# A change to a kernel

A Trainium2 kernel in raw Bass. Each change is traced through the code before it is run; then its result is given, and at the end why.

## The inputs

The reference program's inputs, by name, type and shape:

~~~text
L0_attn_a_x: float32 [4, 512, 256]
L0_attn_a_Wq: float32 [256, 1280]
L0_attn_a_Wdkv: float32 [256, 64]
L0_attn_a_Wkr: float32 [256, 64]
L0_attn_a_Wukv: float32 [64, 512]
L0_attn_a_Wo: float32 [256, 256]
L0_attn_b_residual: float32 [2, 256, 256]
L0_attn_b_W_in: float32 [256, 1344]
L0_attn_b_conv_w: float32 [768, 4]
L0_attn_b_conv_b: float32 [768]
L0_attn_b_A_log: float32 [64]
L0_attn_b_D: float32 [64]
L0_attn_b_dt_bias: float32 [64]
L0_attn_b_norm_w: float32 [512]
L0_attn_b_W_out: float32 [512, 256]
L0_attn_b_mup_vector: float32 [1344]
L0_ffn_W1: float32 [8, 256, 512]
L0_ffn_b1: float32 [8, 512]
L0_ffn_W2: float32 [8, 512, 512]
L0_ffn_b2: float32 [8, 512]
L0_ffn_W3: float32 [8, 512, 256]
L0_ffn_b3: float32 [8, 256]
L0_ffn_Wg: float32 [256, 8]
L0_ffn_bg: float32 [8]
~~~

## The kernel

This version passes the check below. Parts that the changes do not touch are left out, as marked.

~~~python
from contextlib import ExitStack
import numpy as np
import concourse.bass as bass
from concourse import mybir
F32 = mybir.dt.float32
F16 = mybir.dt.float16
BF16 = mybir.dt.bfloat16
I32 = mybir.dt.int32
ALU = mybir.AluOpType
ACT = mybir.ActivationFunctionType
AX = mybir.AxisListType
ds = bass.ds
P = 128
B, S, D = 4, 512, 256
NT = B * S // P
TB = S // P
KD = D // P
EPS = 1e-5
NH, DH, DR, LAT = 16, 16, 64, 64
# ... lines 20 to 33 left out
    def sb(self, name, shape, dt=F32):
        return self.ctx.enter_context(self.nc.sbuf_tensor(f"{self.stage}_{name}", shape, dt))
# ... lines 36 to 44 left out
    def sem(self, name):
        self.sems.append(self.ctx.enter_context(self.nc.semaphore(f"{self.stage}_{name}")))
        return self.sems[-1]
# ... lines 48 to 60 left out
def wait_alone(eng, sem, value, passed):
    eng.wait_ge(sem, value)
    eng.sem_inc(passed, 1)
class Chain:
    def __init__(self, eng, sem, passed=None):
        self.eng, self.sem, self.passed, self.base, self.n = eng, sem, passed, 0, 0
    def __call__(self, ins):
# ... lines 68 to 71 left out
        else:
            wait_alone(self.eng, self.sem, self.base + self.n, self.passed)
# ... lines 74 to 80 left out
class SplitWeights:
# ... lines 82 to 91 left out
    def scalar(self, act, g):
        for i in self.split_at(g):
            act.wait_ge(self.loaded[i], 16)
            act.activation(whole(self.parts[i][1]), whole(self.staged[i]), ACT.Copy).then_inc(self.high_ready, 1)
# ... lines 96 to 102 left out
def layer_norm_stage(nc, stage, X, XN, XTh, XTl, identf, make_alongside=None):
    G = NT // TB
    with ExitStack() as ctx:
# ... lines 106 to 113 left out
        bank = t.banks()
# ... lines 115 to 122 left out
        def _(dve):
            link = Chain(dve, ordered)
            for g in range(G + 1):
                if g < G:
# ... lines 127 to 132 left out
                    dve.tensor_scalar(mv[:, :, 1], mv[:, :, 1], EPS, None, ALU.add).then_inc(var_ready, 1)
# ... lines 134 to 150 left out
        def _(act):
            for g in range(G + 1):
# ... lines 153 to 155 left out
                if g:
                    for k in range(KD):
                        act.wait_ge(xpose_ready, (g - 1) * KD + k + 1)
                        act.activation(XTh[:, k, tok(g - 1)], bank[(g - 1) % 2 * KD + k][:, :], ACT.Copy).then_inc(high_ready, 1)
# ... lines 160 to 179 left out
def constants_stage(nc, x, cos, sin, X, identf, identb, upper_neg, cosT, sinT):
    with ExitStack() as ctx:
# ... lines 182 to 185 left out
        def _(sp):
            sp.dma_start(X[:, :, :], x.rearrange("b (t p) d -> p (b t) d", p=P)).then_inc(loaded, 16)
            sp.dma_start(cosT[:, :], cos).then_inc(loaded, 16)
            sp.dma_start(sinT[:, :], sin).then_inc(loaded, 16)
            sp.wait_ge(loaded, 48)
        @block.gpsimd
        def _(pool):
            pool.memset(identf[:, :], 0.0).then_inc(cleared, 1)
            pool.memset(upper_neg[:, :], 0.0).then_inc(cleared, 1)
            pool.wait_ge(cleared, 2)
            pool.affine_select(out=identf[:, :], in_=identf[:, :], compare_op=ALU.not_equal, fill=1.0, base=0,
                               pattern=[[-1, P]], channel_multiplier=1).then_inc(made, 1)
            pool.affine_select(out=upper_neg[:, :], in_=upper_neg[:, :], compare_op=ALU.is_ge, fill=-1e30, base=0,
                               pattern=[[-1, P]], channel_multiplier=1).then_inc(made, 1)
            pool.wait_ge(made, 2)
# ... lines 201 to 207 stand in the diff
    with ExitStack() as ctx:
        t = Tensors(nc, ctx, "att")
# ... lines 210 to 215 stand in the diff
        v = t.sb("v", [P, 2, TB, NH, 2, DH + 1], F16)
        vh, vl = v[:, :, :, :, 0, :], v[:, :, :, :, 1, :]
        both = t.sb("both", [P, TB, DH])
        prob = t.sb("prob", [P, 2, 10 * P])
        pth, ptl = t.sb("pth", [P, 2, 10 * P], F16), t.sb("ptl", [P, 2, 10 * P], F16)
        nmax = t.sb("nmax", [P, 2, TB])
        rinv = t.sb("rinv", [P, TB])
        O = t.sb("O", [P, 2, TB, D])
        oTh, oTl = t.sb("oTh", [P, KD, S], F16), t.sb("oTl", [P, KD, S], F16)
        zeros = t.sb("zeros", [1, D])
        piece, halves = t.sb("piece", [P, 2, PIECE]), t.sb("halves", [P, 2, 2, PIECE], F16)
        bank = t.banks()
        sem = t.sem
        first_ready, second_ready = sem("first_ready"), sem("second_ready")
# ... lines 230 to 235 stand in the diff
        out_ready, inverted, out_copied = sem("out_ready"), sem("inverted"), sem("out_copied")
        passed, zeros_made, rows_cleared, ones_made = sem("passed"), sem("zeros_made"), sem("rows_cleared"), sem("ones_made")
        piece_in, piece_out = [[sem(f"piece_{what}{i}") for i in range(2)] for what in ("in", "out")]
        nope_out, nope_in = {n: sem(f"{n}_out") for n in ("qn", "kn")}, [sem(f"nope_in{i}") for i in range(2)]
        piece_high, piece_low = sem("piece_high"), sem("piece_low")
# ... lines 241 to 244 left out
        START = [("qn", 0), ("lat", 0), ("kn", 0), ("kr", 0), ("pair", 0), ("pair", 1), ("v", 0)]
        def job_at(g):
            b, h = divmod(g, NH)
            if h % 2 == 0:
                pr = g // 2 + 2
                return ("pair", pr) if pr < NPR else None
            name = {1: "oT", 3: "op", 5: "lat", 7: "qn", 9: "kn", 11: "kr", 13: "v"}.get(h)
            n = b - 1 if h < 5 else b + 1
# ... lines 253 to 259 stand in the diff
            if job in nth_second:
                eng.wait_ge(second_drained, nth_second[job] + 1)
        def moved_by(pr):
            return 16 * 4 * (pr // 2 + 1)
        HALF_IN = 16 * 7
        @block.sync
        def _(sp):
            sp.wait_ge(zeros_made, 1)
            sp.dma_start(xn_rows[0:1, :], zeros[:, :]).then_inc(rows_cleared, 16)
            def load(n):
                e, q = divmod(n, PIECES)
                sp.dma_start(piece[:, n % 2, :], ffn_w[e, q, :, :]).then_inc(piece_in[n % 2], 16)
# ... lines 272 to 276 left out
            def put_nope(job):
# ... lines 278 to 281 left out
                for x, part in enumerate((qnh, qnl) if what == "qn" else (knh, knl)):
                    sp.dma_start(nope[what == "kn", x, :, :].rearrange("(t p) n -> p t n", p=P), part[:, :, :]).then_inc(nope_out[what], 16)
            def get_nope(job, half):
                what, b = job
                heads = slice(half * NH // 2, (half + 1) * NH // 2)
                if b:
                    sp.wait_ge(score_ready, 3 * (b * NH - NH // 2 * (1 - half)))
                sp.wait_ge(nope_out[what], 32 * (b + 1))
                for r, x in enumerate((0, 0, 1) if what == "qn" else (0, 1, 0)):
                    rows = slice(DR + r * DH, DR + (r + 1) * DH)
                    to = Q[rows, heads, 1, :] if what == "qn" else KB[rows, heads, :]
                    sp.dma_start(to, nope[what == "kn", x, half * P:(half + 1) * P, :].rearrange("(h d) n -> d h n", d=DH)
                                 ).then_inc(nope_in[half], 16)
            def get_keys(b, half):
# ... lines 296 to 301 stand in the diff
                    sp.wait_ge(score_ready, 3 * (2 * pr + 2 - NH))
                sp.wait_ge(rope_high, turn["pair", pr] + 1)
                for x in range(2):
                    rows = slice(x * DR, (x + 1) * DR)
                    sp.dma_start(Q[0:DR, 2 * p + x, :, :], pair[rows, pr % 2, 0, :].unsqueeze(1).broadcast_to([DR, 2, S])
                                 ).then_inc(moved[pr % 2], 16)
                sp.wait_ge(rope_low, turn["pair", pr] + 1)
                for x in range(2):
                    rows = slice(x * DR, (x + 1) * DR)
                    sp.dma_start(Q[DR:2 * DR, 2 * p + x, 0, :], pair[rows, pr % 2, 1, :]).then_inc(moved[pr % 2], 16)
# ... lines 312 to 319 stand in the diff
            assemble(1)
            for g in range(NG):
# ... lines 322 to 327 stand in the diff
                    get_nope(("kn", b), 1)
                    get_keys(b, 1)
                if b + 1 < B:
                    if h == 9:
                        put_nope(("qn", b + 1))
# ... lines 333 to 347 left out
        def _(pe):
            def project(out, wh, wl, at, width, b):
                tok = slice(b * S, (b + 1) * S)
                for k in range(KD):
                    ins = product3(pe, out, (wh[:, k, at:at + width], wl[:, k, at:at + width]), (XTh[:, k, tok], XTl[:, k, tok]),
                                   k == 0, k == KD - 1)
                return ins
# ... lines 355 to 370 left out
            def keys(x):
                return product3(pe, bank[x][:, :], (wuh[:, x * P:(x + 1) * P], wul[:, x * P:(x + 1) * P]),
                                (ckh[:, :], ckl[:, :]), True, True)
            def wait_inputs(job):
                what, n = job
                if what in ("kn", "v"):
                    wait_drained(pe, ("lat", n))
                if what == "oT":
                    pe.wait_ge(out_copied, (n + 1) * NH)
                if what == "op":
                    wait_drained(pe, ("oT", n))
            def first_half(job):
                if job is None:
                    return
                what, n = job
# ... lines 386 to 391 stand in the diff
                    ins = project(bank[0][:, :], wxh, wxl, KR_AT, P, n)
                elif what == "lat":
                    ins = project(bank[0][0:LAT, :], wxh, wxl, LAT_AT, LAT, n)
                elif what == "qn":
                    ins = project(bank[0][:, :], wxh, wxl, QN_AT, P, n)
                elif what == "kn":
                    ins = keys(0)
                elif what == "v":
                    ins = values(0)
                elif what == "oT":
                    ins = turn_output(n, 0)
                else:
# ... lines 404 to 418 stand in the diff
                elif what == "kn":
                    ins = keys(1)
                elif what == "v":
                    ins = values(1)
                elif what == "oT":
# ... lines 424 to 427 left out
            def scores(g, u):
                b, h = divmod(g, NH)
                if u == 0 and g % 2 == 0:
                    pe.wait_ge(moved[g // 2 % 2], moved_by(g // 2))
                    pe.wait_ge(rope_high, turn["kr", b] + 1)
                    pe.wait_ge(nope_in[h // (NH // 2)], HALF_IN * (b + 1))
# ... lines 434 to 494 left out
        def _(act):
# ... lines 496 to 501 left out
                                         bias=nmax[:, g % 2, i:i + 1])
                ins.then_inc(prob_ready, 1)
            def high_probs(g, c):
                at, n = chunks[c]
                act.wait_ge(pT_ready, 3 * g + c + 1)
# ... lines 507 to 512 stand in the diff
                    act.wait_ge(first_ready, nth[job] + 1)
                else:
                    act.wait_ge(second_ready, nth_second[job] + 1)
                if what in ("qn", "kn") and n:
                    act.wait_ge(nope_out[what], 32 * n)
                if what == "lat":
                    act.activation(ckh[:, :], bank[0][0:LAT, :], ACT.Copy).then_inc(lat_high, 1)
                elif what == "qn":
                    act.activation(qnh[:, x, :], bank[x][:, :], ACT.Copy).then_inc(qn_high, 1)
                elif what == "kn":
                    act.activation(knh[:, x, :], bank[x][:, :], ACT.Copy, scale=ATT_SCALE).then_inc(kn_high, 1)
                elif what == "v":
                    act.activation(vh[:, n % 2, 2 * x:2 * x + 2, :, 0:DH],
                                   bank[x][:, :].rearrange("p (i h d) -> p i h d", i=2, d=DH), ACT.Copy).then_inc(v_high, 1)
                else:
                    act.activation(oTh[:, x, :], bank[x][:, :], ACT.Copy).then_inc(oT_high, 1)
            def high_rope(job):
# ... lines 530 to 533 left out
                act.wait_ge(summed, r + 1)
# ... lines 535 to 566 left out
        def _(dve):
            dve.memset(zeros[:, :], 0.0).then_inc(zeros_made, 1)
            dve.memset(vh[:, :, :, :, DH:DH + 1], 1.0).then_inc(ones_made, 1)
            dve.memset(vl[:, :, :, :, DH:DH + 1], 0.0).then_inc(ones_made, 1)
# ... lines 571 to 582 left out
            def outputs(g):
                at = g % 2 * 2 * P
                return bank[7][:, at:at + TB * 2 * (DH + 1)].rearrange("p (i x d) -> p i x d", x=2, d=DH + 1)
            def invert_sums(g):
                dve.wait_ge(out_ready, g + 1)
                dve.reciprocal(rinv[:, :].unsqueeze(2), outputs(g)[:, :, 0, DH:DH + 1]).then_inc(inverted, 1)
                dve.tensor_copy(both[:, :, :], outputs(g)[:, :, 1, 0:DH]).then_inc(inverted, 1)
                dve.wait_ge(inverted, 3 * g + 2)
                dve.tensor_tensor(both[:, :, :], outputs(g)[:, :, 0, 0:DH], both[:, :, :], ALU.add).then_inc(inverted, 1)
            def normalise(g):
                b, h = divmod(g, NH)
                dve.wait_ge(inverted, 3 * g + 3)
                dve.tensor_tensor(O[:, b % 2, :, h * DH:(h + 1) * DH], both[:, :, :],
# ... lines 596 to 605 stand in the diff
                if what in ("pair", "kr"):
                    r, table = turn[job], sinT if x else cosT
                    if r >= 2:
                        dve.wait_ge(summed, r - 1)
                    to = turned[:, r % 2, x, :]
# ... lines 611 to 617 stand in the diff
                elif what == "lat":
                    dve.wait_ge(lat_high, n + 1)
                    ins = dve.tensor_tensor(ckl[:, :], bank[0][0:LAT, :], ckh[:, :], ALU.subtract)
                elif what == "qn":
                    dve.wait_ge(qn_high, 2 * n + x + 1)
                    ins = dve.tensor_tensor(qnl[:, x, :], bank[x][:, :], qnh[:, x, :], ALU.subtract)
                elif what == "kn":
# ... lines 625 to 627 left out
                elif what == "v":
                    dve.wait_ge(v_high, 2 * n + x + 1)
                    tiles = slice(2 * x, 2 * x + 2)
                    ins = dve.tensor_tensor(vl[:, n % 2, tiles, :, 0:DH], bank[x][:, :].rearrange("p (i h d) -> p i h d", i=2, d=DH),
# ... lines 632 to 635 left out
                ins.then_inc(second_drained if x else first_drained, 1)
# ... lines 637 to 664 left out
                    drain(job, x)
        @block.gpsimd
        def _(pool):
            def sum_rope(job):
                what, n = job
# ... lines 670 to 679 stand in the diff
                if what not in ("pair", "kr"):
                    return
                r = turn[job]
                wait_alone(pool, rope_high, r + 1, passed)
                if what == "kr":
                    if n:
                        for half in range(2):
                            wait_alone(pool, nope_in[half], HALF_IN * n, passed)
                    ins = pool.tensor_tensor(krl[:, :], rope[0:DR, r % 2, :], KA[0:DR, n % 2, :], ALU.subtract)
                else:
                    ins = pool.tensor_tensor(pair[:, n % 2, 1, :], rope[:, r % 2, :], pair[:, n % 2, 0, :], ALU.subtract)
                ins.then_inc(rope_low, 1)
            def high_piece(n):
                wait_alone(pool, piece_in[n % 2], 16 * (n // 2 + 1), passed)
                if n >= 2:
                    wait_alone(pool, piece_out[n % 2], 16 * (n // 2), passed)
                pool.tensor_copy(halves[:, n % 2, 0, :], piece[:, n % 2, :]).then_inc(piece_high, 1)
            def low_piece(n):
                wait_alone(pool, piece_high, n + 1, passed)
# ... lines 699 to 711 left out
def ffn_stage(nc, stage, ins, X, split_w, xn_rows, y_rows, row_moves, c, out):
    G, C = NT // TB, NSLOT * ST // P
    PAIR = TOPK * NT
    identf = c["identf"]
    with ExitStack() as ctx:
        t = Tensors(nc, ctx, stage)
        sb, sem = t.sb, t.sem
# ... lines 719 to 730 left out
        XTh, XTl = (t.at(n, [P, 2, KD, S], F16, second + i * 2 * KD * S * 2) for i, n in enumerate(("XTh", "XTl")))
# ... lines 732 to 739 left out
        tile_start, before, ones = sb("tile_start", [P, NSLOT]), sb("before", [P, P], BF16), sb("ones", [P, P], BF16)
# ... lines 741 to 743 left out
        mask, both = sb("mask", two), sb("both", grid, BF16)
# ... lines 745 to 756 left out
        bank = t.banks()
        loaded, biases = sem("loaded"), sem("biases")
        weights = [sem(f"weights{e}") for e in range(NE)]
# ... lines 760 to 788 left out
        def _(sp):
            sp.dma_start(wg[:, :, :], ins["L0_ffn_Wg"].rearrange("(k p) n -> p k n", p=P)).then_inc(loaded, 16)
            sp.dma_start(bg[:, :], ins["L0_ffn_bg"].unsqueeze(0).broadcast_to([P, NE])).then_inc(loaded, 16)
            def expert(e):
                sp.dma_start(W[:, e * 2 * WCOLS:(e + 1) * 2 * WCOLS], split_w[e, :, :]).then_inc(weights[e], 16)
# ... lines 794 to 801 left out
            sp.dma_start(b3b[:, :, :], ins["L0_ffn_b3"].unsqueeze(0).broadcast_to([P, NE, D])).then_inc(biases, 16)
# ... lines 803 to 807 left out
            for e in range(NE):
                sp.wait_ge(weights[e], 16)
# ... lines 810 to 864 left out
        def _(pe):
            def turn(g):
# ... lines 867 to 931 left out
            def layer3(j):
# ... lines 933 to 935 left out
                for a in range(2):
                    for k in range(KH):
                        rows = slice(a * P, (a + 1) * P)
# ... lines 939 to 954 left out
        def _(act):
# ... lines 956 to 960 left out
            def copy_turned(g):
                if g >= 2:
                    act.wait_ge(logits_ready, g - 1)
                for k in range(KD):
                    act.wait_ge(xpose_ready, g * KD + k + 1)
                    act.activation(XTh[:, g % 2, k, :], bank[g % 2 * KD + k][:, :], ACT.Copy).then_inc(xt_high, 1)
            act.wait_ge(loaded, 32)
            act.activation(wgh[:, :, :], wg[:, :, :], ACT.Copy).then_inc(wg_high, 1)
# ... lines 969 to 988 left out
            def high_in(j):
                act.wait_ge(xT_ready, j + 1)
                act.activation(xTh[:, :, :].rearrange("p k n -> p (k n)"), bank[0][:, :], ACT.Copy).then_inc(xT_high, 1)
# ... lines 992 to 1003 left out
            if out is not None:
                for g in range(G):
                    act.wait_ge(added, (g + 1) * TOPK * TB)
                    act.dma_start(group_rows(out.rearrange("b s d -> (b s) d"), g),
                                  X[:, g * TB:(g + 1) * TB, :]).then_inc(stored, 16)
                act.wait_ge(stored, 16 * G)
        @block.vector
        def _(dve):
            link = Chain(dve, ordered)
            def statistics(g):
# ... lines 1014 to 1020 left out
                dve.tensor_scalar(mv[:, tiles_of, 1], mv[:, tiles_of, 1], EPS, None, ALU.add).then_inc(var_ready, 1)
# ... lines 1022 to 1066 left out
            dve.tensor_tensor(both[:, :, :], mask[:, 0, :, :], mask[:, 1, :, :], ALU.add).then_inc(both_ready, 1)
# ... lines 1068 to 1106 left out
            dve.tensor_tensor(to_rows[:, :], second_f[:, :], place_f[:, :], ALU.add).then_inc(to_ready, 1)
# ... lines 1108 to 1127 left out
            def finish(j, par):
# ... lines 1129 to 1131 left out
                dve.tensor_tensor(y[:, par, :, :], bank[5][:, :].rearrange("p (a d) -> p a d", a=2),
                                  b3b[:, ds(e, 1), :].broadcast_to([P, 2, D]), ALU.add).then_inc(y_ready, 1)
# ... lines 1134 to 1146 left out
            for g in range(G):
                for k in range(TOPK):
# ... lines 1149 to 1152 left out
                    for n in range(TB):
                        dve.scalar_tensor_tensor(X[:, g * TB + n, :], back[:, i % 4, n, :], gate[:, k, g * TB + n:g * TB + n + 1],
                                                 X[:, g * TB + n, :], ALU.mult, ALU.add).then_inc(added, 1)
SH, SP_, SS, SK = 64, 8, 128, 4
CH = 64
SD = SH * SP_
CONV = SD + 2 * SS
CB = CONV // P
PROJ = SD + CONV + SH
XB = SD // P
LOG_TERMS = 8
UNSCALE = 2.0 ** -14
class SsmWeights:
    def __init__(self, t, ins, scratch, wih, wil, conv_w, conv_b, dt_bias, neg_a, d_col):
        self.ins, self.wih, self.wil, self.conv_w, self.conv_b = ins, wih, wil, conv_w, conv_b
# ... lines 1168 to 1173 left out
    def sync(self, sp):
        ins, loaded = self.ins, self.loaded
# ... lines 1176 to 1178 left out
        for half in range(2):
            rows = slice(half * SH, (half + 1) * SH)
            sp.dma_start(self.a_log[rows, :], col("A_log")).then_inc(loaded, 16)
            sp.dma_start(self.dt_bias[rows, :], col("dt_bias")).then_inc(loaded, 16)
# ... lines 1183 to 1198 left out
    def scalar(self, act, g):
        if g == 3:
            act.wait_ge(self.scaled, 1)
            act.activation(self.wih[:, :, :], self.w, ACT.Copy).then_inc(self.high_split, 1)
# ... lines 1203 to 1207 left out
def ssm_out_weights_stage(nc, ins, wo, ident8, picks, select, eps, windows):
    with ExitStack() as ctx:
# ... lines 1210 to 1218 left out
        def _(sp):
            sp.dma_start(wo[:, :, :], ins["L0_attn_b_W_out"].rearrange("(k p) n -> p k n", p=P)).then_inc(loaded, 16)
# ... lines 1221 to 1255 left out
def ssm_project_stage(nc, XTh, XTl, weights, outs, identf):
# ... lines 1257 to 1262 left out
    with ExitStack() as ctx:
        t = Tensors(nc, ctx, "proj")
        sb, sem = t.sb, t.sem
# ... lines 1266 to 1278 left out
        bank = t.banks()
# ... lines 1280 to 1285 left out
        def _(pe):
# ... lines 1287 to 1298 left out
            def project(b):
                tok = ds(b * S, S)
                def conv_block(n):
                    c = ORDER[n]
                    pe.wait_ge(s["tapped"], b * CB + n + 1)
                    for k in range(KD):
                        w = slice(SD + c * P, SD + (c + 1) * P)
                        ins = product3(pe, conv_bank(n)[:, :], (wih[:, k, w], wil[:, k, w]), (XTh[:, k, tok], XTl[:, k, tok]),
                                       k == 0, k == KD - 1)
                    ins.then_inc(s["conv_psum"], 1)
                def gate(c):
                    pe.wait_ge(s["z_done"], b * XB + c + 1)
                    for k in range(KD):
                        w = slice(c * P, (c + 1) * P)
                        ins = product3(pe, bank[3 + c % 2][:, :], (wih[:, k, w], wil[:, k, w]), (XTh[:, k, tok], XTl[:, k, tok]),
                                       k == 0, k == KD - 1)
                    ins.then_inc(s["z_psum"], 1)
                conv_block(0)
                conv_block(1)
                def turn_b():
                    pe.wait_ge(s["silu"], b * CB + 4)
                    pe.wait_ge(s["g_done"], b + 1)
                    for i in range(TB):
                        ins = pe.transpose(bank[7][:, i * P:(i + 1) * P], bc[:, i * P:(i + 1) * P], identf[:, :])
                    ins.then_inc(s["b_psum"], 1)
                def multiply_g():
                    pe.wait_ge(s["silu"], b * CB + 5)
                    pe.wait_ge(s["b_done"], b + 1)
                    for i in range(TB):
                        one = slice(i * P, (i + 1) * P)
                        ins = pe.matmul(bank[7][:, one], bc[:, one], CT[:, ds(b * TB + i, 1), :].rearrange("p a n -> p (a n)"),
                                        start=True, stop=True)
                    ins.then_inc(s["g_psum"], 1)
                for c in range(XB):
                    conv_block(c + 2)
                    gate(c)
                    if c == 1:
                        turn_b()
                    if c == 2:
                        multiply_g()
                pe.wait_ge(s["silu"], b * CB + CB + 3)
                for i in range(TB):
                    pe.wait_ge(s["xt_done"], b * TB + i + 1)
                    for c in range(XB):
                        ins = pe.transpose(bank[5 + i % 2][:, c * P:(c + 1) * P], xc[:, c, i * P:(i + 1) * P], identf[:, :])
                    ins.then_inc(s["xt_psum"], 1)
            def turn(rows, bks, chunks):
# ... lines 1346 to 1361 left out
            pe.wait_ge(s["turned"], 3 * PAIRS)
# ... lines 1363 to 1367 left out
            pe.wait_ge(s["turned"], 5 * PAIRS)
# ... lines 1369 to 1371 left out
        def _(act):
# ... lines 1373 to 1381 left out
            def turned(out, bks, first, chunks):
                for r in range(PAIRS):
                    act.wait_ge(s["turn_psum"], first + r + 1)
                    act.activation(out(r), bank[bks[r]][:, 0:chunks * P].rearrange("p (i b h) -> p b i h", i=chunks, b=2),
                                   ACT.Copy).then_inc(s["turned"], 1)
            def project(b):
                tile = lambda a, i: a[:, ds(b * TB + i, 1), :].rearrange("p a n -> p (a n)")
                def first_tap(n):
# ... lines 1390 to 1392 left out
                    act.activation(taps[:, n % 3, :], bank[n % 3][:, :], ACT.Copy, scale=conv_w[:, c, SK - 1:SK]).then_inc(s["copied"], 1)
# ... lines 1394 to 1413 left out
                for n in range(CB):
# ... lines 1415 to 1419 left out
                    if n == 1:
                        act.wait_ge(s["b_psum"], b + 1)
                        act.activation(Bt[:, ds(b * TB, TB), :].rearrange("p i n -> p (i n)"), bank[7][:, :], ACT.Copy).then_inc(s["b_done"], 1)
                    if n == 2:
                        act.wait_ge(s["g_psum"], b + 1)
                        for par in range(2):
                            rows = slice(par * CH, (par + 1) * CH)
# ... lines 1427 to 1430 left out
                for i in range(TB):
                    act.wait_ge(s["xt_psum"], b * TB + i + 1)
                    act.activation(tile(dtx, i), bank[5 + i % 2][:, :], ACT.Copy).then_inc(s["xt_done"], 1)
# ... lines 1434 to 1438 left out
            for r in range(PAIRS):
                act.wait_ge(s["turn_psum"], PAIRS + r + 1)
                act.activation(Ftok[:, r * S:(r + 1) * S], bank[(7, 0)[r]][:, :], ACT.Copy).then_inc(s["turned"], 1)
# ... lines 1442 to 1447 left out
        def _(dve):
# ... lines 1449 to 1468 left out
            def softplus():
# ... lines 1470 to 1484 left out
                dve.scalar_tensor_tensor(dT, poly, 2.0, u, ALU.mult, ALU.add).then_inc(s["dt_done"], 1)
            def decays():
# ... lines 1487 to 1490 left out
                dve.tensor_tensor_scan(FT[:, :, :].rearrange("p r n -> p (r n)"), dA, starts, 0.0, ALU.mult, ALU.add).then_inc(s["ft_done"], 1)
# ... lines 1492 to 1510 left out
        def _(pool):
# ... lines 1512 to 1515 left out
            wait_alone(pool, s["da_done"], 1, s["passed"])
# ... lines 1517 to 1525 left out
            wait_alone(pool, s["turned"], 5 * PAIRS, s["passed"])
            with pool.Fori(0, NT) as n:
                wait_alone(pool, s["xt_done"], n + 3, s["passed"])
# ... lines 1529 to 1532 left out
        def _(sp):
            for part, (src, done) in enumerate(((hi16, "hi_done"), (lo16, "lo_done"))):
                sp.wait_ge(s[done], 1)
# ... lines 1536 to 1544 left out
def ssm_heads_stage(nc, X, inputs, weights):
    zs, skip, dtx, Bt, G, CT, FT, Etok, dec, piece = inputs
    wo, ident8, picks, select, eps, windows = weights
# ... lines 1548 to 1553 left out
    with ExitStack() as ctx:
        t = Tensors(nc, ctx, "ssm")
        sb, sem = t.sb, t.sem
# ... lines 1557 to 1562 left out
        bank = t.banks(4)
# ... lines 1564 to 1566 left out
        decay_psum, decay_kept, inter_psum, inter_read, mixed = (sem(n) for n in ("decay_psum", "decay_kept", "inter_psum",
# ... lines 1568 to 1570 left out
        ones_done, sum_cleared, passed = sem("ones_done"), sem("sum_cleared"), sem("passed")
# ... lines 1572 to 1585 left out
        def _(pe):
# ... lines 1587 to 1603 left out
            def multiply(p):
# ... lines 1605 to 1610 left out
                for x in range(2):
                    j = 2 * jj + x
                    at, out_rows = AT - j % 4 * SP_, slice(j // 4 * GROUP, (j // 4 + 1) * GROUP)
                    for i in range(TB):
                        for par in range(2):
                            rows = rows_of(par)
# ... lines 1617 to 1645 left out
            def project(b, half):
                pe.wait_ge(gated, b * XB + XB)
                third_free() if half == 0 else fourth_free()
                for i in range(2):
                    at = (2 * half + i) * P
                    for c in range(XB):
                        ins = pe.matmul(bank[2 + half][:, i * D:(i + 1) * D], skip[:, b * XB + c, at:at + P], wo[:, c, :],
                                        start=c == 0, stop=c == XB - 1)
                ins.then_inc(out_psum, 1)
# ... lines 1655 to 1674 left out
        def _(act):
            def window(p):
# ... lines 1677 to 1679 left out
                act.activation(windows[:, p % WINDOWS, :, :, AT:AT + SP_].rearrange("p x i d -> p i x d"),
                               dtx[:, b * TB:(b + 1) * TB, m * 2 * SP_:(m + 1) * 2 * SP_].rearrange("p i (x d) -> p i x d", x=2),
                               ACT.Copy).then_inc(window_done, 1)
            def keep_decay(b, q):
                n = b * XB + q
                act.wait_ge(decay_psum, n + 1)
                if n:
                    act.wait_ge(mixed, n)
                act.activation(carried[:, :], bank[2][:, CH:], ACT.Copy).then_inc(decay_kept, 1)
# ... lines 1689 to 1711 left out
        def _(dve):
            dve.memset(ones[:, :], 1.0).then_inc(ones_done, 1)
            dve.memset(ssum[:, :], 0.0).then_inc(sum_cleared, 1)
            def scan(p):
# ... lines 1716 to 1718 left out
                dve.tensor_tensor_scan(flat(L[:, p % RING, :, :, :]), bank[p % 2][:, :], ident8[:, :], 0.0, ALU.mult,
                                       ALU.add).then_inc(scan_done, 1)
# ... lines 1721 to 1725 left out
            def take_update(b, c):
# ... lines 1727 to 1732 left out
                else:
                    dve.wait_ge(faded, b * (NC - 2) + c)
                    dve.tensor_tensor(states[:, c, :], states[:, c, :], bank[3][:, :], ALU.add).then_inc(state_done, 1)
# ... lines 1736 to 1740 left out
            def read_block(b, q):
                n = b * XB + q
                dve.wait_ge(y_done, b * PAIRS_B + (q // 2 + 1) * 2 * PAIRS_Q)
                dve.wait_ge(mixed, n + 1)
                at = q // 2 * 2
                block_g = skip[:, n, :].rearrange("p (i a n) -> p i a n", i=TB, a=2)
                dve.tensor_tensor(block_g, Y[:, at:at + 2, q % 2, :, :].rearrange("p a i n -> p i a n"), block_g,
                                  ALU.add).then_inc(y_read, 1)
            def read_squares(b, q):
# ... lines 1750 to 1754 left out
                dve.tensor_tensor(ssum[:, :], ssum[:, :], bank[2][:, 0:TB], ALU.add).then_inc(ss_read, 1)
# ... lines 1756 to 1789 left out
        def _(pool):
            def mult(p):
                b = p // PAIRS_B
                wait_alone(pool, scan_done, p + 1, passed)
                if p >= RING:
                    wait_alone(pool, y_done, p - RING + 1, passed)
# ... lines 1796 to 1799 left out
            def weigh(b, i):
                n = b * TB + i
                if n >= 2:
                    wait_alone(pool, upd_psum, min((n - 2) // TB * (NC - 1) + 2 * ((n - 2) % TB) + 2, ((n - 2) // TB + 1) * (NC - 1)), passed)
                pool.tensor_tensor(per_head(edtx[:, n % 2, :]), per_head(dtx[:, n, :]), wide(Etok[:, b, i, :]),
                                   ALU.mult).then_inc(edtx_done, 1)
            def mix(b, q):
                n = b * XB + q
                wait_alone(pool, inter_read, n + 1, passed)
                pool.tensor_tensor(skip[:, n, CH:], skip[:, n, CH:], carried[:, :], ALU.add).then_inc(mixed, 1)
            def gate(b, q):
                n = b * XB + q
                wait_alone(pool, y_read, n + 1, passed)
# ... lines 1813 to 1826 left out
def ssm_layer(nc, ins, X, c):
    with ExitStack() as ctx:
# ... lines 1829 to 1833 left out
        with ExitStack() as inner:
            t = Tensors(nc, inner, "ssmi")
            XTh, XTl = t.sb("XTh", [P, KD, B * S], F16), t.sb("XTl", [P, KD, B * S], F16)
            weights = (t.sb("wih", [P, KD, PROJ], F16), t.sb("wil", [P, KD, PROJ], F16), t.sb("conv_w", [P, CB, SK]),
                       t.sb("conv_b", [P, CB]), t.sb("dt_bias", [P, 1]), t.sb("neg_a", [P, 1]), t.sb("d_col", [P, XB]))
            scratch = inputs[0][:, 0:NT // 2, :].rearrange("p a n -> p (a n)")
            layer_norm_stage(nc, "ln2", X, None, XTh, XTl, c["identf"], lambda t: SsmWeights(t, ins, scratch, *weights))
            ssm_project_stage(nc, XTh, XTl, weights, inputs, c["identf"])
        t = Tensors(nc, ctx, "ssmh")
        weights = (t.sb("wo", [P, XB, D]), t.sb("ident8", [P, S]), t.sb("picks", [P, SH // 2, P], F16),
                   t.sb("select", [P, 2 * XB, P]), t.sb("eps", [P, 1]), t.sb("windows", [P, 2, 2, TB, 7 * SP_]))
        ssm_out_weights_stage(nc, ins, *weights)
        ssm_heads_stage(nc, X, inputs, weights)
def attention_layer(nc, ins, X, c, ffn_w, split_w, nope, xn_rows):
    with ExitStack() as ctx:
        t = Tensors(nc, ctx, "attw")
        identb, upper_neg = t.sb("identb", [P, P], BF16), t.sb("upper_neg", [P, P], BF16)
        cosT, sinT = t.sb("cosT", [P, S]), t.sb("sinT", [P, S])
# ... lines 1852 to 1865 stand in the diff
        t = Tensors(nc, ctx, "main")
        X = t.sb("X", [P, NT, D])
        c = {"identf": t.sb("identf", [P, P])}
        split_w = nc.dram_tensor("split_w", [NE, P, 2 * WCOLS], F16, kind="Internal").ap()
        xn_rows = nc.dram_tensor("xn_rows", [1 + B * S, D], F32, kind="Internal").ap()
        y_rows = nc.dram_tensor("y_rows", [1 + TOPK * B * S + NSLOT * ST // P, D], F32, kind="Internal").ap()
        row_moves = [[[ctx.enter_context(nc.semaphore(f"ffn{n}_{what}{i}")) for i in range(2)]
                      for what in ("xs_loaded", "y_stored")] for n in (1, 2)]
        nope = nc.dram_tensor("nope", [2, 2, NH * DH, S], F16, kind="Internal").ap()
        attention_layer(nc, ins, X, c, ins["ffn_w"], split_w, nope, xn_rows)
        ffn_stage(nc, "ffn1", ins, X, split_w, xn_rows, y_rows, row_moves[0], c, None)
        ssm_layer(nc, ins, X, c)
        ffn_stage(nc, "ffn2", ins, X, split_w, xn_rows, y_rows, row_moves[1], c, out)
def rope_tables():
    inv_freq = np.float32(1.0) / np.power(np.float32(10000.0), np.arange(0, DR, 2, dtype=np.float32) / np.float32(DR))
    freqs = np.arange(S, dtype=np.float32)[:, None] * inv_freq[None, :]
    cos, sin = np.cos(freqs).T, np.sin(freqs).T
    return np.concatenate([cos, cos] * 2), np.concatenate([-sin, sin] * 2)
_INS = ["L0_attn_a_Wo", "L0_attn_b_W_in",
        "L0_attn_b_conv_w", "L0_attn_b_conv_b", "L0_attn_b_A_log", "L0_attn_b_D", "L0_attn_b_dt_bias", "L0_attn_b_norm_w",
        "L0_attn_b_W_out", "L0_attn_b_mup_vector", "L0_ffn_b1", "L0_ffn_b2", "L0_ffn_b3", "L0_ffn_Wg", "L0_ffn_bg"]
def attention_weights(Wq, Wdkv, Wkr, Wukv):
    Wq, Wdkv, Wkr, Wukv = (np.asarray(w) for w in (Wq, Wdkv, Wkr, Wukv))
# ... lines 1889 to 1898 stand in the diff
    return one.reshape(NE, P, PIECES, PIECE).transpose(0, 2, 1, 3)
def kernel(**inputs):
    import concourse.bacc as bacc
    from concourse.bass_utils import run_bass_kernel_spmd as run
    cos, sin = rope_tables()
    arrays = {"x": inputs["L0_attn_a_x"], "cos": cos, "sin": sin} | {n: inputs[n] for n in _INS}
    arrays |= attention_weights(*(inputs[f"L0_attn_a_{n}"] for n in ("Wq", "Wdkv", "Wkr", "Wukv")))
    arrays["ffn_w"] = expert_pieces(inputs["L0_ffn_W1"], inputs["L0_ffn_W2"], inputs["L0_ffn_W3"])
    nc = bacc.Bacc("TRN2", target_bir_lowering=False, num_devices=1)
    given, placed = {}, {}
    for name, a in arrays.items():
        given[f"in_{name}"] = np.ascontiguousarray(a)
# ... lines 1911 to 1916 left out
~~~

## The check

Each version is built for the chip and then run in the instruction-level simulator with its race detector on. The run must end, and the outputs must be finite and agree with the reference within bounds. A version can fail by a data race, a semaphore race, a deadlock, NaN or inf, wrong values, a read of memory that it has not written, or a refusal by the build. The simulator fills memory that was never written with NaN and refuses most reads of bytes that still belong to an earlier tile.

## Change 1, to the kernel above

~~~diff
--- before.py
+++ after.py
@@ -201,7 +201,7 @@
             pool.tensor_copy(identb[:, :], identf[:, :]).then_inc(made, 1)
             pool.wait_ge(made, 3)
 def attention_stage(nc, X, XTh, XTl, weights, identf, identb, upper_neg, cosT, sinT, ffn_w, split_w, nope, xn_rows):
-    (wrh, wrl), (wth, wtl), (wxh, wxl), (wuh, wul), (woh, wol) = weights
+    (wrh, wrl), (wxh, wxl), (wuh, wul), (woh, wol) = weights
     QN_AT, LAT_AT, KR_AT, KT_AT = 0, NH * DH, NH * DH + LAT, NH * DH + LAT + P
     NG, NPR = B * NH, B * NH // 2
     QK = DR + 3 * DH
@@ -210,6 +210,7 @@
         Q, KB = t.sb("Q", [P, NH, 2, S], F16), t.sb("KB", [P, NH, S], F16)
         KA, krl = t.sb("KA", [P, 2, S], F16), t.sb("krl", [DR, S], F16)
         turned, rope = t.sb("turned", [P, 2, 2, S]), t.sb("rope", [P, 2, S])
+        swapped = t.sb("swapped", [P, 2, S])
         pair = t.sb("pair", [P, 2, 2, S], F16)
         qnh, qnl, knh, knl = (t.sb(n, [P, 2, S], F16) for n in ("qnh", "qnl", "knh", "knl"))
         ckh, ckl = t.sb("ckh", [LAT, S], F16), t.sb("ckl", [LAT, S], F16)
@@ -230,6 +231,8 @@
         first_drained, second_drained = sem("first_drained"), sem("second_drained")
         summed, rope_high, rope_low = sem("summed"), sem("rope_high"), sem("rope_low")
         moved = [sem(f"moved{i}") for i in range(2)]
+        swap_ready, swap_in = sem("swap_ready"), [sem(f"swap_in{i}") for i in range(2)]
+        sin_done = sem("sin_done")
         lat_high, qn_high, kn_high, v_high, oT_high = (sem(n) for n in ("lat_high", "qn_high", "kn_high", "v_high", "oT_high"))
         score_ready, max_ready, prob_ready = sem("score_ready"), sem("max_ready"), sem("prob_ready")
         pT_ready, pT_high, pT_low = sem("pT_ready"), sem("pT_high"), sem("pT_low")
@@ -253,7 +256,7 @@
             return (name, n) if name and 0 <= n < B else None
         done = START + [job_at(g) for g in range(NG) if job_at(g)] + [("oT", B - 1), ("op", B - 1)]
         nth = {job: n for n, job in enumerate(done)}
-        nth_second = {job: n for n, job in enumerate(j for j in done if j[0] != "lat")}
+        nth_second = {job: n for n, job in enumerate(j for j in done if j[0] not in ("lat", "pair"))}
         turn = {job: n for n, job in enumerate(j for j in done if j[0] in ("pair", "kr"))}
         def wait_drained(eng, job):
             eng.wait_ge(first_drained, nth[job] + 1)
@@ -296,6 +299,12 @@
                 heads = slice(half * NH // 2, (half + 1) * NH // 2)
                 sp.wait_ge(rope_low, turn["kr", b] + 1)
                 sp.dma_start(KB[0:DR, heads, :], krl[:, :].unsqueeze(1).broadcast_to([DR, NH // 2, S])).then_inc(nope_in[half], 16)
+            def swap_rows(pr):
+                sp.wait_ge(swap_ready, pr + 1)
+                r = turn["pair", pr]
+                for x in range(4):
+                    rows, others = (slice(y * DR // 2, (y + 1) * DR // 2) for y in (x, x ^ 1))
+                    sp.dma_start(swapped[rows, pr % 2, :], turned[others, r % 2, 1, :]).then_inc(swap_in[pr % 2], 16)
             def assemble(pr):
                 p = pr % (NH // 2)
                 if pr >= NH // 2:
@@ -312,8 +321,10 @@
             put_nope(("qn", 0))
             put_nope(("kn", 0))
             get_nope(("qn", 0), 0)
+            swap_rows(0)
             get_keys(0, 0)
             get_nope(("kn", 0), 0)
+            swap_rows(1)
             assemble(0)
             load(0)
             load(1)
@@ -322,6 +333,8 @@
                 b, h = divmod(g, NH)
                 if g % 2 == 0 and g >= 2 and g // 2 + 1 < NPR:
                     assemble(g // 2 + 1)
+                if g % 2 == 0 and g // 2 + 2 < NPR:
+                    swap_rows(g // 2 + 2)
                 if h == 1:
                     get_nope(("qn", b), 1)
                 if h == 3:
@@ -386,6 +399,8 @@
                 wait_inputs(job)
                 if nth[job]:
                     pe.wait_ge(first_drained, nth[job])
+                    if done[nth[job] - 1][0] == "pair":
+                        pe.wait_ge(swap_ready, done[nth[job] - 1][1] + 1)
                 if what == "pair":
                     ins = project(bank[0][:, :], wrh, wrl, n % (NH // 2) * P, P, n // (NH // 2))
                 elif what == "kr":
@@ -404,15 +419,13 @@
                     ins = project_output(0)
                 ins.then_inc(first_ready, 1)
             def second_half(job):
-                if job is None or job[0] == "lat":
+                if job is None or job[0] in ("lat", "pair"):
                     return
                 what, n = job
                 wait_inputs(job)
                 if nth_second[job]:
                     pe.wait_ge(second_drained, nth_second[job])
-                if what == "pair":
-                    ins = project(bank[1][:, :], wth, wtl, n % (NH // 2) * P, P, n // (NH // 2))
-                elif what == "kr":
+                if what == "kr":
                     ins = project(bank[1][:, :], wxh, wxl, KT_AT, P, n)
                 elif what == "qn":
                     ins = project(bank[1][:, :], wxh, wxl, QN_AT + P, P, n)
@@ -507,6 +520,13 @@
                 act.activation(pth[:, g % 2, at:at + n], bank[5 + (3 * g + c) % 2][:, 0:n], ACT.Copy).then_inc(pT_high, 1)
             def high_half(job, x):
                 what, n = job
+                if what == "pair" and x == 0:
+                    r = turn[job]
+                    act.wait_ge(first_ready, nth[job] + 1)
+                    if r >= 2:
+                        act.wait_ge(summed, r - 1)
+                    act.activation(turned[:, r % 2, 1, :], bank[0][:, :], ACT.Copy).then_inc(swap_ready, 1)
+                    return
                 if what not in ("lat", "qn", "kn", "v", "oT") or (what == "lat" and x):
                     return
                 if x == 0:
@@ -596,10 +616,12 @@
                                   rinv[:, :].unsqueeze(2).broadcast_to([P, TB, DH]), ALU.mult).then_inc(out_copied, 1)
             def drain(job, x):
                 what, n = job
-                if what == "lat" and x:
+                if what in ("lat", "pair") and x:
                     return
                 if what in ("pair", "kr", "op"):
-                    if x == 0:
+                    if what == "pair":
+                        dve.wait_ge(swap_ready, n + 1)
+                    elif x == 0:
                         dve.wait_ge(first_ready, nth[job] + 1)
                     else:
                         dve.wait_ge(second_ready, nth_second[job] + 1)
@@ -611,7 +633,7 @@
                     if what == "kr":
                         ins = dve.scalar_tensor_tensor(to, bank[x][:, :], ATT_SCALE, table[:, :], ALU.mult, ALU.mult)
                     else:
-                        ins = dve.tensor_tensor(to, bank[x][:, :], table[:, :], ALU.mult)
+                        ins = dve.tensor_tensor(to, turned[:, r % 2, 1, :], cosT[:, :], ALU.mult)
                 elif what == "op":
                     xt = X[:, n * TB + 2 * x:n * TB + 2 * x + 2, :].rearrange("p i d -> p (i d)")
                     ins = dve.tensor_tensor(xt, bank[x][:, :], xt, ALU.add)
@@ -670,10 +692,18 @@
                 if what not in ("pair", "kr"):
                     return
                 r = turn[job]
+                if what == "pair":
+                    wait_alone(pool, swap_in[n % 2], 64 * (n // 2 + 1), passed)
+                    pool.tensor_tensor(swapped[:, n % 2, :], swapped[:, n % 2, :], sinT[:, :], ALU.mult).then_inc(sin_done, 1)
+                    wait_alone(pool, sin_done, n + 1, passed)
                 wait_alone(pool, first_drained, nth[job] + 1, passed)
-                wait_alone(pool, second_drained, nth_second[job] + 1, passed)
+                if what == "kr":
+                    wait_alone(pool, second_drained, nth_second[job] + 1, passed)
                 if r >= 2:
                     wait_alone(pool, rope_high, r - 1, passed)
+                if what == "pair":
+                    pool.tensor_tensor(rope[:, r % 2, :], turned[:, r % 2, 0, :], swapped[:, n % 2, :], ALU.add).then_inc(summed, 1)
+                    return
                 pool.tensor_tensor(rope[:, r % 2, :], turned[:, r % 2, 0, :], turned[:, r % 2, 1, :], ALU.add).then_inc(summed, 1)
             def low_rope(job):
                 what, n = job
@@ -1852,14 +1882,14 @@
         constants_stage(nc, ins["x"], ins["cos"], ins["sin"], X, c["identf"], identb, upper_neg, cosT, sinT)
         pair = lambda name, shape: (t.sb(name + "h", shape, F16), t.sb(name + "l", shape, F16))
         XTh, XTl = pair("XT", [P, KD, B * S])
-        wr, wt, wx = pair("wr", [P, KD, NH * DR]), pair("wt", [P, KD, NH * DR]), pair("wx", [P, KD, NH * DH + LAT + 4 * DR])
+        wr, wx = pair("wr", [P, KD, NH * DR]), pair("wx", [P, KD, NH * DH + LAT + 4 * DR])
         wu, wo = pair("wu", [LAT, NH * 2 * DH]), pair("wo", [P, KD, D])
         rows = lambda a: a.rearrange("(k p) n -> p k n", p=P)
         parts = [
-            (rows(ins["att_turned"][0]), *wr), (rows(ins["att_turned"][1]), *wt), (rows(ins["att_mixed"]), *wx),
+            (rows(ins["att_rope"]), *wr), (rows(ins["att_mixed"]), *wx),
             (ins["att_up"], *wu), (rows(ins["L0_attn_a_Wo"]), *wo)]
         layer_norm_stage(nc, "ln0", X, None, XTh, XTl, c["identf"], lambda t: SplitWeights(t, parts))
-        attention_stage(nc, X, XTh, XTl, (wr, wt, wx, wu, wo), c["identf"], identb, upper_neg, cosT, sinT, ffn_w,
+        attention_stage(nc, X, XTh, XTl, (wr, wx, wu, wo), c["identf"], identb, upper_neg, cosT, sinT, ffn_w,
                         split_w, nope, xn_rows)
 def build(nc, ins, out):
     with ExitStack() as ctx:
@@ -1889,10 +1919,9 @@
     q = Wq.reshape(D, NH, HD)
     rope, nope = q[:, :, DH:], q[:, :, :DH].reshape(D, NH * DH)
     swap = lambda w: np.concatenate([w[..., HALF:], w[..., :HALF]], axis=-1)
-    turned = np.stack([rope.reshape(D, NH * DR), swap(rope).reshape(D, NH * DR)])
     mixed = np.concatenate([nope, Wdkv, Wkr, Wkr, swap(Wkr), swap(Wkr)], axis=1)
     up = Wukv.reshape(LAT, NH, 2, DH).transpose(0, 2, 1, 3).reshape(LAT, 2 * NH * DH)
-    return {"att_turned": turned, "att_mixed": mixed, "att_up": up}
+    return {"att_rope": rope.reshape(D, NH * DR), "att_mixed": mixed, "att_up": up}
 def expert_pieces(W1, W2, W3):
     rows = lambda w: np.asarray(w).reshape(NE, -1, P, w.shape[2]).transpose(0, 2, 1, 3).reshape(NE, P, -1)
     one = np.concatenate([rows(W1), rows(W2), rows(W3)], axis=2)
~~~

### Trace

1. The diff, hunk by hunk.
- Weights tuple: `(wth, wtl)` goes.
- New `swapped` [P, 2, S] fp32, 4096 bytes per partition.
- New semaphores `swap_ready`, `swap_in[2]`, `sin_done`.
- `nth_second` now also omits "pair".
- `swap_rows(pr)`: four SP copies from `turned[.., r % 2, 1, :]` to `swapped[.., pr % 2, :]`.
- Calls of it in SP's prologue and at even g while `g // 2 + 2 < NPR`.
- PE `first_half`: extra wait on `swap_ready` after a pair. `second_half`: no pairs, so bank 1 is free of them.
- ACT `high_half`: copies bank 0 to `turned[:, r % 2, 1, :]`.
- DVE `drain`: a pair has only x=0, and reads `turned` slot 1 times `cosT`.
- Pool `sum_rope`: multiplies `swapped` by `sinT`, then adds.
- Layer and host: `wt`, one part and `att_turned` go; `att_rope` comes.

2. Is the arithmetic the same? Previously half 1 was X @ swap(rope) times `sinT`. `swap` exchanges the two 32-column halves of a head. A pair has two heads of 64 rows on 128 partitions. `swap_rows` with x=0..3 gives rows 0-31 from 32-63, 32-63 from 0-31, 64-95 from 96-127, 96-127 from 64-95. This is the same exchange on output rows. `sinT` is [-sin, sin] twice, 32 rows each, still applied after the exchange. The cosine half is bank 0 times `cosT`, through an fp32 copy, so nothing is rounded to fp16. The values agree.

3. Do the host names match? `ins["att_rope"]` is [D, 1024], and `rows` makes [P, 2, 1024], the shape of `wr`. `project(bank[0], wrh, wrl, n % 8 * P, ...)` covers columns 0..1023. `att_mixed` is unchanged, with the doubled `swap(Wkr)` at KT_AT for kr. No printed line still uses `wth` or `att_turned`.

4. Counts on the second half. `second_half` on PE and `drain(job, 1)` on DVE both return for pairs, so neither `second_ready` nor `second_drained` moves. START gives nth_second qn=0, kn=1, kr=2, v=3. PE before kr waits `second_drained` ≥ 2, met by qn and kn. Before v it waits 3, met by kr. DVE for v waits `second_ready` 4; ACT uses the same table. Pool asks for second_drained only under `if what == "kr":`. `wait_drained` tests membership. No pair key is looked up, because ACT's new branch returns at x=0, and x=1 meets `what not in (...)`.

5. Who writes `swap_ready`, and does n + 1 name pair n? ACT alone increments it, once per pair. Pairs appear in `done` as 0, 1, then g//2+2 at even g, up to 31. After ACT's count of n+1, pair n is copied, so DVE, SP and PE all name it properly.

6. Can bank 0 be overwritten while ACT reads? For the job after pair 0, pair 1 (nth 5), PE waits `first_drained` ≥ 5 and `swap_ready` ≥ 1. DVE increments first_drained for pair 0 only after `dve.wait_ge(swap_ready, n + 1)`, so ACT's read is complete by either wait. DVE no longer touches bank 0 for pairs, hence no collision between ACT and DVE.

7. Reuse of `turned[:, r % 2, 1, :]`. Turns: kr0=0, pair0=1, pair1=2, pair2=3. Pair 1 rewrites slot 0 after `summed` ≥ 1, which is kr0's sum. Pair 2 rewrites slot 1 after `summed` ≥ 2, pair 0's sum. Before that sum Pool waited `swap_in[0]` ≥ 64 (the DMA source reads landed) and `first_drained` (DVE's read and its cosine write). A later kr, with DVE writing both halves, waits `summed` ≥ r-1 and gets the same cover. At the end, pair 31 reuses the slot of the second preceding rope job, by the same rule.

8. Reuse of `swapped[:, pr % 2, :]`. For pair 2, SP waits `swap_ready` ≥ 3. ACT gave that after `summed` ≥ 2, so Pool's last read of slot 0 for pair 0 has ended. With a kr between, as around h=11, the job at r-2 is still no earlier in turn than pair pr-2, and Pool sums in order. The slot is clear.

9. Can `swap_in` be met by mixed increments? Each pair adds 4 x 16 = 64. Pool waits 64 for pairs 0 and 1, 128 for 2 and 3, and 1024 for 30 and 31. Pair pr+2's copies cannot issue before Pool's sum for pr, so no foreign increments fill the count. The full multiple is required, as the Trainium skill's DMA page on semaphores asks (only the full 16 per transfer means all data landed).

10. Pool on itself: the product in place increments `sin_done`, and `wait_alone(pool, sin_done, n + 1, passed)` precedes the add. That orders the read after the write. All operands are fp32 SBUF, so the rule that GpSimd cannot touch PSUM is respected. `rope[:, r % 2, :]` keeps the wait `rope_high` ≥ r-1, and Pool's own earlier low read was ahead of it under the old scheme too; with slot parity unchanged, `low_rope` of r-2 increments `rope_low`. Whether its completion is waited on Pool is in the old order of unprinted calls.

11. Deadlock in the prologue? `swap_rows(0)` needs ACT's copy of pair 0, which needs PE after kr0 drained. kr0's drain has r=0 and waits for nothing from SP. `get_keys(0, 0)` waits for `rope_low` of kr0, and if Pool sums pair 0 before that low part, its `swap_in` is already issued. `swap_rows(1)` needs `summed` ≥ 1 only. `assemble(0)` and `assemble(1)` follow both swaps.

12. Deadlock in the loop? At g=0 SP does `swap_rows(2)`, for the job of g=0. At g=2, `assemble(2)` first, then `swap_rows(3)`. Scores at g=4 need assemble(2), issued at SP's g=2 after only swap_rows(2). A middle trip, g=16: `assemble(9)` waits score_ready 3*(20-16)=12, long met; then `swap_rows(10)`. At the last ones, g=58 gives swap_rows(31), g=60 assembles 31, and g=60 makes no swap (32 is not below 32). ACT's copy precedes DVE's drain, as for qn and `qn_high`.

13. The exact placing of `load` and piece stores against Pool's `sum_rope` is left out, as are the loops of ACT and Pool. One cycle would be SP awaiting a piece that Pool handles after a sum whose swap is still unissued; no printed line shows one. `split_at` is left out too; four parts remain.

14. Space: the two removed `wt` halves free 2 x 4096 bytes, and `swapped` takes 4096, so the layer shrinks. ACT's PSUM read into fp32 SBUF is legal, and the DMA has fp32 at both ends, so no cast on SP.

15. Weighing: every new edge closes. The riskiest new access is SP's DMA read of `turned` slot 1 against its next writer, closed by `wait_alone(pool, swap_in[n % 2], 64 * (n // 2 + 1), passed)` ahead of `summed`, and ACT's `summed` wait. What remains is a hang through the unprinted piece order or a fixed part index in `split_at`. The forecast is a pass.

Verdict before the run: it passes the check (chance of passing: 82 in 100).

### Result

The version passed the check. It also gave the right result on a Trainium2 chip.

## Why change 1 passed

A near version failed with a data race:

~~~text
PsumBankConflict: PSUM bank conflict (core 0): Activation READ(att_bank0) and the earlier DVE READ(att_bank0) both use PSUM bank 0, partitions 0-31, and nothing orders them: the earlier instruction is DVE instruction #79 and engine Activation is only synchronized with DVE instructions through #78.
Prior Instruction I-6224 : DVE TensorTensor wait:S[att_first_ready]>=5 out=[dt.float32@att_turned_set+1024:[[2048, 128], [1, 512]]] in=[dt.float32@att_bank0_set:[[512, 128], [1, 512]], dt.float32@attw_cosT_set:[[512, 128], [1, 512]]] op=AluOpType.mult  update:S[att_first_drained]++1
[cut]
~~~

From that version to this one:

~~~diff
--- before.py
+++ after.py
@@ -620,5 +620,7 @@
                     return
                 if what in ("pair", "kr", "op"):
-                    if x == 0:
+                    if what == "pair":
+                        dve.wait_ge(swap_ready, n + 1)
+                    elif x == 0:
                         dve.wait_ge(first_ready, nth[job] + 1)
                     else:
@@ -632,5 +634,5 @@
                         ins = dve.scalar_tensor_tensor(to, bank[x][:, :], ATT_SCALE, table[:, :], ALU.mult, ALU.mult)
                     else:
-                        ins = dve.tensor_tensor(to, bank[x][:, :], table[:, :], ALU.mult)
+                        ins = dve.tensor_tensor(to, turned[:, r % 2, 1, :], cosT[:, :], ALU.mult)
                 elif what == "op":
                     xt = X[:, n * TB + 2 * x:n * TB + 2 * x + 2, :].rearrange("p i d -> p (i d)")
~~~

The change makes a second engine need bank 0 for each pair: ACT copies it to `turned[:, r % 2, 1, :]`, and DVE still needs the same values for the cosine product. That is where it could most easily have broken.

For pair 0, both near-version readers could start on `first_ready` alone. Pair 0 has `nth` 4, so ACT and DVE each wait for 5, as the message's `wait:S[att_first_ready]>=5` shows. The output at `att_turned_set+1024` is slot 1, half 0, the place for turn 1, and with the wait for 5 that is pair 0. Nothing ordered the two reads. The rule is in the message, and the Trainium skill's PSUM page agrees: two engines on one bank and quadrant collide, ScalarE and VectorE reads included, and colliding readers mostly get wrong data.

Here `dve.wait_ge(swap_ready, n + 1)` holds DVE until ACT's copy is complete, and `dve.tensor_tensor(to, turned[:, r % 2, 1, :], cosT[:, :], ALU.mult)` reads SBUF, so DVE leaves bank 0 alone for pairs. PE refills the bank only after `first_drained` and, following a pair, after `pe.wait_ge(swap_ready, done[nth[job] - 1][1] + 1)`.

The slot ACT writes is free because ACT waits for `summed` at `r - 1`. Pool raises that count for a pair only after `swap_in` has its full 64 per pair, so the copies out of the slot have landed.

The trace in hindsight. The forecast was right. Step 6 decided it: it names ACT's read of bank 0, the DVE wait on `swap_ready` and the absence of a DVE read there. Steps 7 to 9 close the slot reuse.

Step 4 is false in "DVE for v waits `second_ready` 4": DVE's v branch waits `v_high` at 2 * n + x + 1, which is 2 for x = 1 and n = 0; the wait for `second_ready` 4 is ACT's.

Step 11 is false in "`swap_rows(1)` needs `summed` ≥ 1 only": it waits `swap_ready` ≥ 2, and ACT's copy behind that also needs `first_ready` ≥ 6.

Step 10's order of low and sum calls and step 13 rested on left-out lines; the pass shows no fault from them in the simulator, and the chip run gave the right result.

To carry over. When a change adds a second engine that reads a PSUM bank and quadrant that another engine reads, check that its read and the existing engine's read of that bank and quadrant are ordered, as by a semaphore, even if both only read, or that one engine takes the data from an SBUF copy after waiting for it.
